# A change to a kernel

A Trainium2 kernel in raw Bass. Each change is traced through the code before it is run; then its result is given, and at the end why.

## The inputs

From the reference program:

~~~python
kernel_name = 'mk_gnn_resnorm_d2_gnn_r8_2eb014'
~~~

The reference program's inputs, by name, type and shape:

~~~text
x: float32 [6250, 128]
src: int32 [106250]
dst: int32 [106250]
edge_attr_128: float32 [106250, 128]
L0_gnn_W_msg_w: float32 [128, 256]
L0_gnn_W_msg_b: float32 [128]
L0_gnn_W_app_w: float32 [128, 256]
L0_gnn_W_app_b: float32 [128]
L1_gnn_W1: float32 [256, 128]
L1_gnn_b1: float32 [128]
L1_gnn_W2: float32 [128, 1]
L1_gnn_b2: float32 [1]
L1_gnn_gamma: float32 [128]
L1_gnn_beta: float32 [128]
~~~

## The kernel

This version passes the check below. Parts that the changes do not touch are left out, as marked.

~~~python
import concourse.bass as bass
from concourse import mybir
from contextlib import ExitStack
F32 = mybir.dt.float32
BF16 = mybir.dt.bfloat16
I32 = mybir.dt.int32
ALU = mybir.AluOpType
ACT = mybir.ActivationFunctionType
AX_X = mybir.AxisListType.X
E, N, D = 106250, 6250, 128
P = 128
TILES = 8
GE = P * TILES
G = -(-E // GE)
# ... lines 15 to 17 left out
SLOTS = 4
TURNS = G // SLOTS
W = 128
NB = G // 2
BN = -(-N // NB)
NPAD = NB * BN
LAST_BN = N - (NB - 1) * BN
BASE_MAX = NPAD - W
EPS = 1e-5
NO_NODE = 30000
DMA = 16
LAG0 = 4
LN0_STEPS, LN1_STEPS = 6, 10
# ... lines 31 to 38 stand in the diff
        return ctx.enter_context(nc.sbuf_tensor(name, shape, dt))
    def sem(name):
        return ctx.enter_context(nc.semaphore(name))
    def sems(name, n):
        return [sem(f"{name}{k}") for k in range(n)]
    with ctx:
        table = nc.dram_tensor("table", (NPAD, 2 * D), F32, kind="Internal").ap()
        q_parts = nc.dram_tensor("q_parts", (NPAD, 3 * D), BF16, kind="Internal").ap()
        rel_rows = nc.dram_tensor("rel_rows", (G, GE), BF16, kind="Internal").ap()
        src_g = src[0:FULL * GE].rearrange("(g p j) -> g p j", p=P, j=TILES)
        dst_g = dst[0:FULL * GE].rearrange("(g p j) -> g p j", p=P, j=TILES)
        edge_g = edge[0:FULL * GE, :].rearrange("(g p j) d -> g p (j d)", p=P, j=TILES)
# ... lines 51 to 57 left out
        ones = sb("ones", [P, P])
        iota_w = sb("iota_w", [P, W])
        iota_i = sb("iota_i", [P, W], I32)
        iota_pi = sb("iota_pi", [P, 1], I32)
        iota_p = sb("iota_p", [P, 1])
# ... lines 63 to 74 left out
        high = sb("high", [G, 1])
        base = sb("base", [G, 1])
        floor_i = sb("floor_i", [G, 1], I32)
        floor = sb("floor", [G, 1])
        spread = sb("spread", [G, 1])
        fits = sb("fits", [G, 2])
        ok = sb("ok", [G, 1])
        base_l = sb("base_l", [G, P])
        base_bc = sb("base_bc", [P, G])
        base_i = sb("base_i", [1, G], I32)
        ok_i = sb("ok_i", [1, 1], I32)
        no_node = sb("no_node", [P, TILES], I32)
        src_slot = sb("src_slot", [P, SLOTS, TILES], I32)
        dst_slot = sb("dst_slot", [P, SLOTS, TILES], I32)
# ... lines 89 to 95 stand in the diff
        x_blk = sb("x_blk", [BN, 2, D])
        n_x = sb("n_x", [D, 2, BN])
        n_e = sb("n_e", [D, 2, BN])
        n_deg = sb("n_deg", [1, 2, BN])
        hsT = sb("hsT", [D, 2, BN])
# ... lines 101 to 114 left out
        rel_bc = sb("rel_bc", [P, SLOTS, GE], BF16)
        ST = sb("ST", [P, SLOTS, TILES, P], BF16)
# ... lines 117 to 126 left out
        ps_agg = [bank("ps_agg0"), bank("ps_agg1")]
# ... lines 128 to 132 left out
        src_in0, dst_in, edge_in, gath0 = sems("src_in0_", 4), sems("dst_in", 4), sems("edge_in", 4), sems("gath0_", 4)
        pad_in = sem("pad_in")
        rel_done, s_ready, sum_ready, agg0, acc0 = (sem(n) for n in ("rel_done", "s_ready", "sum_ready", "agg0", "acc0"))
# ... lines 136 to 141 left out
        src_in1, gath1, row_in, q_in = sems("src_in1_", 4), sems("gath1_", 4), sems("row_in", 4), sems("q_in", 4)
        st_ready, h_done, dot_done, sig_done, sw_ready, agg1, acc1 = (
            sem(n) for n in ("st_ready", "h_done", "dot_done", "sig_done", "sw_ready", "agg1", "acc1"))
# ... lines 145 to 148 left out
        with pro as block:
            @block.sync
            def _(sp):
                sp.wait_ge(memset_ok, 1)
                sp.dma_start(dst_nat[0:FULL, :], dst[0:FULL * GE].rearrange("(g e) -> g e", e=GE)).then_inc(ld_dst, DMA)
                sp.dma_start(dst_nat[FULL:G, 0:REST], dst[FULL * GE:E].rearrange("(g e) -> g e", g=1)).then_inc(ld_dst, DMA)
# ... lines 155 to 165 left out
            def _(pool):
                nc.gpsimd.iota(iota_i[:, :], pattern=[[1, W]], base=0, channel_multiplier=0).then_inc(iota_ok, 1)
# ... lines 168 to 170 left out
                nc.gpsimd.affine_select(out=ident[:, :], in_=ident[:, :], compare_op=ALU.not_equal, fill=1.0, base=0,
                                        pattern=[[-1, P]], channel_multiplier=1).then_inc(ident_ok, 1)
            @block.vector
            def _(dve):
# ... lines 175 to 184 left out
                nc.vector.tensor_scalar(floor_i[:, :], iota_pi[0:G, :], 1, None, ALU.arith_shift_right).then_inc(memset_ok, 1)
# ... lines 186 to 191 left out
                nc.vector.tensor_reduce(high[:, :], dst_f[:, :], AX_X, ALU.max).then_inc(dve_pro, 1)
# ... lines 193 to 195 left out
                nc.vector.tensor_scalar(rel_nat[:, :], dst_f[:, :], base[:, 0:1], None, ALU.subtract).then_inc(dve_pro, 1)
# ... lines 197 to 200 left out
                nc.vector.tensor_scalar(fits[:, 0:1], spread[:, :], float(W - 1), None, ALU.is_le).then_inc(dve_pro, 1)
# ... lines 202 to 210 left out
            def _(pe):
# ... lines 212 to 217 left out
                nc.tensor.matmul(ps4[2][:, 0:1], ones[0:1, :], b2_row[:, :], start=True, stop=True).then_inc(pe_pro, 1)
                pe.wait_ge(dve_pro, 7)
                nc.tensor.matmul(ps_agg[0][:, 0:G], base_l[:, :], ident[0:G, 0:G], start=True, stop=True)
                nc.tensor.matmul(ps_agg[1][0:1, 0:1], ok[:, :], ones[0:G, 0:1], start=True, stop=True).then_inc(pe_pro, 1)
# ... lines 222 to 252 left out
        def pe_products0(pe, b, v, turn):
            a, c = ps4[2 * v], ps4[2 * v + 1]
            pe.wait_ge(cut, b + 1)
            pe.wait_ge(x_in[v], DMA * (turn + 1))
            if there(b - 2):
                pe.wait_ge(q_steps, b - 1)
                pe.wait_ge(p_cp, b - 1)
            nc.tensor.matmul(a[:, 0:BN], waT, n_x[:, v, :], start=True, stop=False)
            nc.tensor.matmul(a[:, 0:BN], wbT, n_e[:, v, :], start=False, stop=False)
            nc.tensor.matmul(a[:, 0:BN], b_msg_row, n_deg[:, v, :], start=False, stop=True)
            nc.tensor.transpose(a[:, D:D + BN], x_blk[:, v, :], ident[0:BN, 0:BN])
            nc.tensor.matmul(c[0:BN, 3 * D:3 * D + 1], n_deg[:, v, :], ones[0:1, 0:1], start=True, stop=True).then_inc(prod, 1)
# ... lines 265 to 270 left out
        def pe_mix0(pe, b, v):
            c = ps4[2 * v + 1]
            pe.wait_ge(prod_cp, b + 1)
            nc.tensor.matmul(c[0:BN, 0:D], hsT[:, v, :], wdT, start=True, stop=True)
            nc.tensor.matmul(c[0:BN, D:2 * D], xT[:, v, :], wcT, start=True, stop=False)
            nc.tensor.matmul(c[0:BN, D:2 * D], ones[0:1, 0:BN], b_app_row, start=False, stop=True).then_inc(mix, 1)
        def dve_norm0(dve, b, v):
# ... lines 278 to 285 left out
            nc.vector.tensor_tensor(z[:, v, :], z[:, v, :], c[0:BN, D:2 * D], ALU.add).then_inc(ln0, 1)
            dve.wait_ge(ln0, LN0_STEPS * b + 2)
            nc.vector.scalar_tensor_tensor(y[:, v, :], z[:, v, :], 0.0, x_blk[:, v, :], ALU.max, ALU.add).then_inc(ln0, 1)
# ... lines 289 to 292 left out
        def pe_turn0(pe, b, v):
            pe.wait_ge(ln0, LN0_STEPS * (b + 1))
            nc.tensor.transpose(ps4[2 * v + 1][:, 2 * D:2 * D + BN], tab_blk[:, v, 0:D], ident[0:BN, 0:BN]).then_inc(x1_tr, 1)
# ... lines 296 to 300 left out
        def pe_pq0(pe, b, v):
            a, c = ps4[2 * v], ps4[2 * v + 1]
            pe.wait_ge(x1_cp, b + 1)
            nc.tensor.matmul(c[0:BN, 0:D], x1T[:, v, :], w1_sb[:, 0:D], start=True, stop=False)
            nc.tensor.matmul(c[0:BN, 0:D], ones[0:1, 0:BN], b1_row, start=False, stop=True)
            nc.tensor.matmul(a[0:BN, 3 * D:4 * D], x1T[:, v, :], w1_sb[:, D:2 * D], start=True, stop=True).then_inc(pq, 1)
        def dve_parts0(dve, b, v):
            q = ps4[2 * v][0:BN, 3 * D:4 * D]
            hi, mid, lo = (q_blk[:, v, k * D:(k + 1) * D] for k in range(3))
            dve.wait_ge(pq, b + 1)
            if there(b - 2):
                dve.wait_ge(tab_out[v], DMA * (b - v))
            nc.vector.tensor_copy(hi, q).then_inc(q_split, 1)
            dve.wait_ge(q_split, 3 * b + 1)
            nc.vector.tensor_tensor(q_rest[:, v, 0, :], q, hi, ALU.subtract).then_inc(q_split, 1)
            dve.wait_ge(q_split, 3 * b + 2)
            nc.vector.tensor_copy(mid, q_rest[:, v, 0, :]).then_inc(q_split, 1)
            dve.wait_ge(q_split, 3 * b + 3)
            nc.vector.tensor_tensor(lo, q_rest[:, v, 0, :], mid, ALU.subtract).then_inc(q_steps, 1)
        def act_rstd0(act, b, v):
            act_rstd(act, ln0, LN0_STEPS * b + 3, rstd0, b, v)
        def act_store0(act, b, v):
            act.wait_ge(pq, b + 1)
            if there(b - 2):
                act.wait_ge(tab_out[v], DMA * (b - v))
            nc.scalar.copy(tab_blk[:, v, D:2 * D], ps4[2 * v + 1][0:BN, 0:D]).then_inc(p_cp, 1)
            act.wait_ge(p_cp, b + 1)
# ... lines 328 to 334 stand in the diff
            sp.dma_start(x_blk[0:size, v, :], x[bass.ds(BN * b, size), :]).then_inc(x_in[v], DMA)
        def act_cut1(act, b, v):
            act.wait_ge(sum_tr, b)
            nc.scalar.copy(n_x[:, v, :], acc_x[:, bass.ds(BN * b, BN)]).then_inc(cut1, 1)
        def pe_turn1(pe, b, v):
            pe.wait_ge(cut1, b + 1)
            if there(b - 2):
                pe.wait_ge(ln1, LN1_STEPS * (b - 2) + 1)
            nc.tensor.transpose(ps_fin[v][0:BN, 0:D], n_x[:, v, :], ident[:, :]).then_inc(sum_tr, 1)
        def dve_norm1(dve, b, v, turn):
            at = LN1_STEPS * b
            dve.wait_ge(sum_tr, b + 1)
            dve.wait_ge(x1_in[v], DMA * (turn + 1))
            nc.vector.tensor_tensor(z[:, v, :], ps_fin[v][0:BN, 0:D], x_blk[:, v, :], ALU.add).then_inc(ln1, 1)
# ... lines 349 to 353 left out
            nc.vector.tensor_tensor(y[:, v, :], z[:, v, :], beta_bc[0:BN, :], ALU.add).then_inc(ln1, 1)
            dve.wait_ge(ln1, at + 6)
            nc.vector.tensor_tensor(z[:, v, :], y[:, v, :], x_blk[:, v, :], ALU.add).then_inc(ln1, 1)
            dve.wait_ge(ln1, at + 7)
            if there(b - 2):
                dve.wait_ge(fin_out[v], DMA // 2 * (b - v))
            norm_steps(dve, ln1, at + 7, rstd1, 2 * b + 1, v, z[:, v, :], fin[:, v, :])
        def act_rstd1(act, b, v):
            for k, after in enumerate((1, 7)):
                act_rstd(act, ln1, LN1_STEPS * b + after, rstd1, NB + 2 * b + k, v)
# ... lines 364 to 370 stand in the diff
        def accumulate(dve, psum_cols, into, at):
            return nc.vector.tensor_tensor(into[:, bass.ds(at, W)], into[:, bass.ds(at, W)], psum_cols, ALU.add)
        def tables_stored(eng):
            for v in range(2):
                eng.wait_ge(tab_out[v], NB * DMA)
        def weights(dve, u, g, first_bank):
            dve.wait_ge(h_done, g + 1)
# ... lines 378 to 383 left out
            nc.vector.tensor_scalar(expm1[:, u, :], expm[:, u, :], 1.0, None, ALU.add).then_inc(w_steps, 1)
# ... lines 385 to 390 left out
        def windowed():
            with nc.Block() as block:
                @block.sync
                def _(sp):
                    def load(i, u, last=False):
# ... lines 396 to 398 left out
                        if last:
                            sp.dma_start(src_slot[0:REST_P, u, :], src_rest).then_inc(src_in0[u], DMA)
                            sp.dma_start(src_slot[REST_P:REST_P + 1, u, 0:REST_J], src_end).then_inc(src_in0[u], DMA)
                        else:
                            sp.dma_start(src_slot[:, u, :], src_g[g]).then_inc(src_in0[u], DMA)
                        if there(i - 1):
                            sp.wait_ge(rel_done, g - SLOTS + 1)
                        if last:
                            sp.dma_start(dst_slot[:, u, :], no_node[:, :]).then_inc(pad_in, DMA)
                            sp.wait_ge(pad_in, DMA)
                            sp.dma_start(dst_slot[0:REST_P, u, :], dst_rest).then_inc(dst_in[u], DMA)
                            sp.dma_start(dst_slot[REST_P:REST_P + 1, u, 0:REST_J], dst_end).then_inc(dst_in[u], DMA)
                        else:
                            sp.dma_start(dst_slot[:, u, :], dst_g[g]).then_inc(dst_in[u], DMA)
                        if there(i - 1):
                            sp.wait_ge(agg0, g - SLOTS + 1)
                        if last:
                            sp.dma_start(ring[0:REST_P, u, GE:2 * GE], edge_rest).then_inc(edge_in[u], DMA)
# ... lines 417 to 424 stand in the diff
                        for u in range(SLOTS):
# ... lines 426 to 439 stand in the diff
                            nc.gpsimd.indirect_dma_start(
                                out=ring[:, u, j * D:(j + 1) * D], out_offset=None, in_=x,
                                in_offset=bass.IndirectOffsetOnAxis(ap=src_slot[:, u, j:j + 1], axis=0),
                            ).then_inc(gath0[u], DMA)
                    for n in range(2 * SLOTS):
                        gather(*divmod(n, SLOTS))
                    with pool.Fori(2, TURNS - 1) as i:
                        for u in range(SLOTS):
                            gather(i, u)
                    for u in range(SLOTS):
                        gather(TURNS - 1, u)
                @block.vector
                def _(dve):
                    def sums(i, u):
                        g = SLOTS * i + u
                        at = dve.value_load(base_i[0:1, bass.ds(g, 1)], min_val=0, max_val=BASE_MAX)
                        dve.wait_ge(agg0, g + 1)
                        if there(g - 1):
                            dve.wait_ge(acc0, g)
                        ps = ps_agg[u % 2]
# ... lines 460 to 491 stand in the diff
                        for u in range(SLOTS):
                            step(i, u)
# ... lines 494 to 499 stand in the diff
                    dve_parts0(dve, NB - 1, 1)
                    dve.wait_ge(cut, NB)
                    nc.vector.memset(acc_x[:, :], 0.0).then_inc(cleared, 1)
                @block.tensor
                def _(pe):
                    def summed(u, at, lhs_at):
                        for j in range(TILES):
                            nc.tensor.matmul(ps_agg[u % 2][:, at:at + W],
                                             ring[:, u, lhs_at + j * D:lhs_at + (j + 1) * D], S[:, u, j, :],
                                             start=j == 0, stop=j == TILES - 1)
                    def step(i, u):
                        g = SLOTS * i + u
                        b, v = 2 * i + u // 2 - 2, u // 2
                        pe.wait_ge(gath0[u], TILES * DMA * (i + 1))
                        pe.wait_ge(s_ready, g + 1)
# ... lines 515 to 538 stand in the diff
                        for u in range(SLOTS):
# ... lines 540 to 545 stand in the diff
                        phase(NB - 1, 1)
                @block.scalar
# ... lines 548 to 568 stand in the diff
                        phase(act, NB - 1, 1)
                    tables_stored(act)
            with nc.Block() as block:
                @block.sync
                def _(sp):
                    def load(i, u, last=False):
                        g = SLOTS * i + u
                        if there(i - 1):
                            sp.wait_ge(gath1[u], TILES * DMA * i)
                        if last:
                            sp.dma_start(src_slot[0:REST_P, u, :], src_rest).then_inc(src_in1[u], DMA)
                            sp.dma_start(src_slot[REST_P:REST_P + 1, u, 0:REST_J], src_end).then_inc(src_in1[u], DMA)
                        else:
                            sp.dma_start(src_slot[:, u, :], src_g[g]).then_inc(src_in1[u], DMA)
                        if there(i - 1):
                            wait_apart(sp, st_ready, g - SLOTS + 1)
                        sp.dma_start(rel_bc[:, u, :], rel_rows[bass.ds(g, 1), :].to_broadcast([P, GE])).then_inc(row_in[u], DMA)
                        at = sp.value_load(base_i[0:1, bass.ds(g, 1)], min_val=0, max_val=BASE_MAX)
# ... lines 587 to 594 stand in the diff
                        for u in range(SLOTS):
# ... lines 596 to 609 stand in the diff
                            nc.gpsimd.indirect_dma_start(
                                out=ring[:, u, 2 * j * D:2 * (j + 1) * D], out_offset=None, in_=table,
                                in_offset=bass.IndirectOffsetOnAxis(ap=src_slot[:, u, j:j + 1], axis=0),
                            ).then_inc(gath1[u], DMA)
                    for n in range(2 * SLOTS):
                        gather(*divmod(n, SLOTS))
                    with pool.Fori(2, TURNS - 1) as i:
                        for u in range(SLOTS):
                            gather(i, u)
                    for u in range(SLOTS):
                        gather(TURNS - 1, u)
                @block.vector
                def _(dve):
                    def sums(i, u):
                        g = SLOTS * i + u
                        at = dve.value_load(base_i[0:1, bass.ds(g, 1)], min_val=0, max_val=BASE_MAX)
                        dve.wait_ge(agg1, g + 1)
# ... lines 627 to 650 stand in the diff
                        weights(dve, u, g, 2 * (u % 2))
                        if there(i - 1):
                            dve.wait_ge(agg1, g - SLOTS + 1)
                        for j in range(TILES):
# ... lines 655 to 666 stand in the diff
                @block.tensor
                def _(pe):
                    def pre_activation(i, u):
                        g = SLOTS * i + u
                        pe.wait_ge(gath1[u], TILES * DMA * (i + 1))
                        pe.wait_ge(q_in[u], DMA * (i + 1))
                        pe.wait_ge(st_ready, g + 1)
                        if there(g - 2):
                            pe.wait_ge(dot_done, g - 1)
                        for j in range(TILES):
                            cols = ps4[2 * (u % 2) + j // 4][:, (j % 4) * D:(j % 4 + 1) * D]
                            nc.tensor.matmul(cols, ident[:, :], ring[:, u, (2 * j + 1) * D:(2 * j + 2) * D], start=True, stop=False)
                            for k in range(3):
                                last = nc.tensor.matmul(cols, ST[:, u, j, :], q_win[:, u, k * D:(k + 1) * D],
                                                        start=False, stop=k == 2)
                        last.then_inc(h_done, 1)
# ... lines 683 to 691 left out
                    def step(i, u):
                        b, v = 2 * i + u // 2 - 2, u // 2
                        pre_activation(i, u)
                        if u % 2 == 1 and there(b):
                            pe_turn1(pe, b, v)
                        before = back(i, u, 1)
                        if there(before[0]):
                            summed(*before)
# ... lines 700 to 708 left out
                def _(act):
                    def step(i, u):
                        b, v = 2 * i + u // 2 - 2, u // 2
                        if u % 2 == 1 and there(b):
                            act.wait_ge(acc1, 2 * b + LAG0)
                            act_cut1(act, b, v)
                        before = back(i, u, 1)
                        if there(before[0]):
                            exp_logit(act, before[1], SLOTS * before[0] + before[1])
                        if u % 2 == 1 and there(b):
                            act_rstd1(act, b, v)
                            act_store1(act, b, v)
# ... lines 721 to 726 left out
                    act.wait_ge(acc1, G)
# ... lines 728 to 733 left out
                    for v in range(2):
                        act.wait_ge(fin_out[v], DMA * NB // 2)
        def general():
# ... lines 737 to 740 left out
            def blocks(eng, step):
                for v in range(2):
                    step(v, v, 0)
                with eng.Fori(1, NB // 2 - 1) as t:
                    for v in range(2):
                        step(2 * t + v, v, t)
                for v in range(2):
                    step(NB - 2 + v, v, NB // 2 - 1)
            def load_indices(sp, g, last, acc, src_in):
                sp.wait_ge(acc, WINDOWS * g + 1)
                if last:
                    sp.dma_start(src_slot[0:REST_P, 0, :], src_rest).then_inc(src_in, DMA)
                    sp.dma_start(src_slot[REST_P:REST_P + 1, 0, 0:REST_J], src_end).then_inc(src_in, DMA)
                    sp.dma_start(dst_slot[:, 0, :], no_node[:, :]).then_inc(pad_in, DMA)
                    sp.wait_ge(pad_in, DMA if acc is acc0 else 2 * DMA)
                    sp.dma_start(dst_slot[0:REST_P, 0, :], dst_rest).then_inc(dst_in[0], DMA)
                    sp.dma_start(dst_slot[REST_P:REST_P + 1, 0, 0:REST_J], dst_end).then_inc(dst_in[0], DMA)
                else:
                    sp.dma_start(src_slot[:, 0, :], src_g[g]).then_inc(src_in, DMA)
                    sp.dma_start(dst_slot[:, 0, :], dst_g[g]).then_inc(dst_in[0], DMA)
            def start_windows(dve, g, last, groups_before):
                dve.wait_ge(dst_in[0], DMA * (groups_before + g + 1 + last))
                nc.vector.tensor_scalar(rel[:, 0:TILES], dst_slot[:, 0, :], float(W), None, ALU.add).then_inc(rel_done, 1)
            def next_window(dve, n):
                dve.wait_ge(rel_done, n)
                nc.vector.tensor_scalar(rel[:, 0:TILES], rel[:, 0:TILES], float(-W), None, ALU.add).then_inc(rel_done, 1)
                dve.wait_ge(rel_done, n + 1)
            REL_STEPS = WINDOWS + 1
            L1_REL = G * REL_STEPS
            with nc.Block() as block:
                @block.sync
                def _(sp):
                    def step(g, last):
                        load_indices(sp, g, last, acc0, src_in0[0])
                        if last:
                            sp.dma_start(ring[0:REST_P, 0, GE:2 * GE], edge_rest).then_inc(edge_in[0], DMA)
                            sp.dma_start(ring[REST_P:REST_P + 1, 0, GE:GE + REST_J * D], edge_end).then_inc(edge_in[0], DMA)
                        else:
                            sp.dma_start(ring[:, 0, GE:2 * GE], edge_g[g]).then_inc(edge_in[0], DMA)
                    groups(sp, step)
                @block.gpsimd
                def _(pool):
                    def step(g, last):
                        wait_apart(pool, src_in0[0], DMA * (g + 1 + last))
                        wait_apart(pool, acc0, WINDOWS * g + 1)
                        for j in range(TILES):
                            nc.gpsimd.indirect_dma_start(
                                out=ring[:, 0, j * D:(j + 1) * D], out_offset=None, in_=x,
                                in_offset=bass.IndirectOffsetOnAxis(ap=src_slot[:, 0, j:j + 1], axis=0),
                            ).then_inc(gath0[0], DMA)
                    groups(pool, step)
                @block.vector
                def _(dve):
                    def step(g, last):
                        start_windows(dve, g, last, 0)
                        with dve.Fori(0, WINDOWS) as k:
# ... lines 797 to 800 left out
                            done.then_inc(s_ready, 1)
                            dve.wait_ge(s_ready, n + 1)
                            nc.vector.tensor_reduce(S_sum[:, 0, :], S[:, 0, :, :].rearrange("p j w -> p w j"), AX_X,
                                                    ALU.add).then_inc(sum_ready, 1)
                            dve.wait_ge(agg0, n + 1)
# ... lines 806 to 808 left out
                            accumulate(dve, ps_agg[0][0:1, 2 * W:3 * W], acc_deg, W * k).then_inc(acc0, 1)
# ... lines 810 to 812 left out
                def _(pe):
                    def step(g, last):
                        pe.wait_ge(gath0[0], TILES * DMA * (g + 1))
                        wait_apart(pe, edge_in[0], DMA * (g + 1 + last))
                        with pe.Fori(0, WINDOWS) as k:
                            n = WINDOWS * g + k
                            pe.wait_ge(s_ready, n + 1)
                            pe.wait_ge(acc0, n + 1)
                            for at, lhs_at in ((0, 0), (W, GE)):
                                for j in range(TILES):
                                    nc.tensor.matmul(ps_agg[0][:, at:at + W], ring[:, 0, lhs_at + j * D:lhs_at + (j + 1) * D],
                                                     S[:, 0, j, :], start=j == 0, stop=j == TILES - 1)
                            pe.wait_ge(sum_ready, n + 1)
                            nc.tensor.matmul(ps_agg[0][0:1, 2 * W:3 * W], ones[:, 0:1], S_sum[:, 0, :], start=True,
                                             stop=True).then_inc(agg0, 1)
                    groups(pe, step)
# ... lines 829 to 835 stand in the diff
                        dve_norm0(dve, b, v)
                        dve_parts0(dve, b, v)
                    blocks(dve, step)
                @block.tensor
                def _(pe):
                    def step(b, v, t):
                        pe_products0(pe, b, v, t)
                        pe_mix0(pe, b, v)
                        pe_turn0(pe, b, v)
                        pe_pq0(pe, b, v)
                    blocks(pe, step)
                @block.scalar
                def _(act):
                    def step(b, v, t):
                        act_cut0(act, b, v)
                        act_products0(act, b, v)
                        act_rstd0(act, b, v)
                        act_turn0(act, b, v)
                        act_store0(act, b, v)
                    act.wait_ge(acc0, WINDOWS * G + 1)
                    blocks(act, step)
                    tables_stored(act)
            with nc.Block() as block:
                @block.sync
                def _(sp):
                    def step(g, last):
                        load_indices(sp, g, last, acc1, src_in1[0])
                        if last:
                            sp.dma_start(dst_slot[0:REST_P, 1, :], dst_rest).then_inc(row_in[0], DMA)
                            sp.dma_start(dst_slot[REST_P:REST_P + 1, 1, 0:REST_J], dst_end).then_inc(row_in[0], DMA)
                        else:
                            sp.dma_start(dst_slot[:, 1, :], dst_g[g]).then_inc(row_in[0], DMA)
                    groups(sp, step)
                @block.gpsimd
                def _(pool):
                    def step(g, last):
                        wait_apart(pool, src_in1[0], DMA * (g + 1 + last))
                        wait_apart(pool, row_in[0], DMA * (g + 1 + last))
                        wait_apart(pool, acc1, WINDOWS * g + 1)
                        for j in range(TILES):
                            nc.gpsimd.indirect_dma_start(
                                out=ring[:, 0, 2 * j * D:2 * (j + 1) * D], out_offset=None, in_=table,
                                in_offset=bass.IndirectOffsetOnAxis(ap=src_slot[:, 0, j:j + 1], axis=0),
                            ).then_inc(gath1[0], DMA)
                            nc.gpsimd.indirect_dma_start(
                                out=q_rows[:, 3 * j * D:3 * (j + 1) * D], out_offset=None, in_=q_parts,
                                in_offset=bass.IndirectOffsetOnAxis(ap=dst_slot[:, 1, j:j + 1], axis=0),
                            ).then_inc(gath1[1], DMA)
                    groups(pool, step)
                @block.vector
                def _(dve):
                    def step(g, last):
# ... lines 888 to 890 left out
                        with dve.Fori(0, WINDOWS) as k:
# ... lines 892 to 899 left out
                            accumulate(dve, ps_agg[0][:, 0:W], acc_x, W * k).then_inc(acc1, 1)
# ... lines 901 to 903 left out
                def _(pe):
                    def step(g, last):
# ... lines 906 to 914 left out
                        done.then_inc(h_done, 1)
# ... lines 916 to 927 left out
            with nc.Block() as block:
# ... lines 929 to 938 left out
                def _(act):
                    def step(b, v, t):
                        act_cut1(act, b, v)
                        act_rstd1(act, b, v)
                        act_store1(act, b, v, LAST_BN if isinstance(b, int) and b == NB - 1 else BN)
                    act.wait_ge(acc1, WINDOWS * G + 1)
                    blocks(act, step)
                    for v in range(2):
                        act.wait_ge(fin_out[v], DMA * NB // 2)
# ... lines 948 to 968 left out
~~~

## The check

Each version is built for the chip and then run in the instruction-level simulator with its race detector on. The run must end, and the outputs must be finite and agree with the reference within bounds. A version can fail by a data race, a semaphore race, a deadlock, NaN or inf, wrong values, a read of memory that it has not written, or a refusal by the build. The simulator fills memory that was never written with NaN and refuses most reads of bytes that still belong to an earlier tile.

## Change 1, to the kernel above

~~~diff
--- before.py
+++ after.py
@@ -31,8 +31,12 @@
 WINDOWS = -(-NPAD // W)
 def back(i, u, d):
     return i + (u - d) // SLOTS, (u - d) % SLOTS
+def ahead(i, u):
+    return i + (u + 1) // SLOTS, (u + 1) % SLOTS
 def there(i):
     return not isinstance(i, int) or i >= 0
+def is_last(i, u):
+    return isinstance(i, int) and SLOTS * i + u == G - 1
 def build(nc, x, src, dst, edge, w_msg, b_msg, w_app, b_app, w1, b1, w2, b2, gamma, beta, out):
     ctx = ExitStack()
     def sb(name, shape, dt=F32):
@@ -89,7 +93,7 @@
         rel = sb("rel", [P, G * TILES])
         ring = sb("ring", [P, SLOTS, 2 * GE])
         S = sb("S", [P, SLOTS, TILES, W])
-        S_sum = sb("S_sum", [P, 2, W])
+        S_sum = sb("S_sum", [P, SLOTS, W])
         acc_x = sb("acc_x", [D, WINDOWS * W])
         acc_e = sb("acc_e", [D, WINDOWS * W])
         acc_deg = sb("acc_deg", [1, WINDOWS * W])
@@ -328,7 +332,7 @@
             act.wait_ge(q_steps, b + 1)
             act.dma_start(table[bass.ds(BN * b, BN), :], tab_blk[:, v, :]).then_inc(tab_out[v], DMA)
             act.dma_start(q_parts[bass.ds(BN * b, BN), :], q_blk[:, v, :]).then_inc(tab_out[v], DMA)
-        def sp_x_block(sp, b, v, turn, size=BN):
+        def sp_x_block(sp, b, v, size=BN):
             if there(b - 2):
                 wait_apart(sp, ln0, LN0_STEPS * (b - 2) + 3)
                 sp.wait_ge(prod, b - 1)
@@ -364,7 +368,7 @@
         def act_store1(act, b, v, size=BN):
             act.wait_ge(ln1, LN1_STEPS * (b + 1))
             act.dma_start(out[bass.ds(BN * b, size), :], fin[0:size, v, :]).then_inc(fin_out[v], DMA)
-        def sp_x1_block(sp, b, v, size=BN):
+        def sp_x1_block(sp, b, v):
             if there(b - 2):
                 sp.wait_ge(ln1, LN1_STEPS * (b - 2) + 7)
             sp.dma_start(x_blk[:, v, :], table[bass.ds(BN * b, BN), 0:D]).then_inc(x1_in[v], DMA)
@@ -417,8 +421,9 @@
                             sp.dma_start(ring[REST_P:REST_P + 1, u, GE:GE + REST_J * D], edge_end).then_inc(edge_in[u], DMA)
                         else:
                             sp.dma_start(ring[:, u, GE:2 * GE], edge_g[g]).then_inc(edge_in[u], DMA)
-                        if u % 2 == 1:
-                            sp_x_block(sp, 2 * i + u // 2, u // 2, i, LAST_BN if last else BN)
+                        b, v = 2 * i + u // 2 - 1, 1 - u // 2
+                        if u % 2 == 1 and there(b):
+                            sp_x_block(sp, b, v)
                     for n in range(2 * SLOTS):
                         load(*divmod(n, SLOTS))
                     with sp.Fori(2, TURNS - 1) as i:
@@ -426,14 +431,12 @@
                             load(i, u)
                     for u in range(SLOTS):
                         load(TURNS - 1, u, last=u == SLOTS - 1)
+                    sp_x_block(sp, NB - 1, 1, LAST_BN)
                 @block.gpsimd
                 def _(pool):
                     def gather(i, u):
                         g = SLOTS * i + u
-                        if isinstance(i, int) and i == TURNS - 1 and u == SLOTS - 1:
-                            pool.wait_ge(src_in0[u], DMA * (i + 2))
-                        else:
-                            pool.wait_ge(src_in0[u], DMA * (i + 1))
+                        pool.wait_ge(src_in0[u], DMA * (i + 1 + is_last(i, u)))
                         if there(i - 1):
                             wait_apart(pool, agg0, g - SLOTS + 1)
                         for j in range(TILES):
@@ -460,32 +463,33 @@
                         accumulate(dve, ps[:, 0:W], acc_x, at)
                         accumulate(dve, ps[:, W:2 * W], acc_e, at)
                         accumulate(dve, ps[0:1, 2 * W:3 * W], acc_deg, at).then_inc(acc0, 1)
+                    def one_hots(i, u):
+                        g = SLOTS * i + u
+                        dve.wait_ge(dst_in[u], DMA * (i + 1 + is_last(i, u)))
+                        nc.vector.tensor_scalar(rel[:, bass.ds(TILES * g, TILES)], dst_slot[:, u, :],
+                                                base_bc[:, bass.ds(g, 1)], None, ALU.subtract).then_inc(rel_done, 1)
+                        dve.wait_ge(rel_done, g + 1)
+                        if there(i - 1):
+                            dve.wait_ge(agg0, g - SLOTS + 1)
+                        for j in range(TILES):
+                            last = nc.vector.tensor_scalar(S[:, u, j, :], iota_w[:, :],
+                                                           rel[:, bass.ds(TILES * g + j, 1)], None, ALU.is_equal)
+                        last.then_inc(s_ready, 1)
+                        dve.wait_ge(s_ready, g + 1)
+                        nc.vector.tensor_reduce(S_sum[:, u, :], S[:, u, :, :].rearrange("p j w -> p w j"), AX_X,
+                                                ALU.add).then_inc(sum_ready, 1)
                     def step(i, u):
-                        g = SLOTS * i + u
-                        if not (isinstance(i, int) and i == TURNS):
-                            if isinstance(i, int) and i == TURNS - 1 and u == SLOTS - 1:
-                                dve.wait_ge(dst_in[u], DMA * (i + 2))
-                            else:
-                                dve.wait_ge(dst_in[u], DMA * (i + 1))
-                            nc.vector.tensor_scalar(rel[:, bass.ds(TILES * g, TILES)], dst_slot[:, u, :],
-                                                    base_bc[:, bass.ds(g, 1)], None, ALU.subtract).then_inc(rel_done, 1)
-                            dve.wait_ge(rel_done, g + 1)
-                            if there(i - 1):
-                                dve.wait_ge(agg0, g - SLOTS + 1)
-                            for j in range(TILES):
-                                last = nc.vector.tensor_scalar(S[:, u, j, :], iota_w[:, :],
-                                                               rel[:, bass.ds(TILES * g + j, 1)], None, ALU.is_equal)
-                            last.then_inc(s_ready, 1)
-                            dve.wait_ge(s_ready, g + 1)
-                            nc.vector.tensor_reduce(S_sum[:, u % 2, :], S[:, u, :, :].rearrange("p j w -> p w j"), AX_X,
-                                                    ALU.add).then_inc(sum_ready, 1)
+                        if not is_last(i, u):
+                            one_hots(*ahead(i, u))
                         before = back(i, u, 1)
                         if there(before[0]):
                             sums(*before)
                         b, v = 2 * i + u // 2 - 2, u // 2
+                        if u % 2 == 0 and there(b - 1):
+                            dve_parts0(dve, b - 1, 1 - v)
                         if u % 2 == 1 and there(b):
                             dve_norm0(dve, b, v)
-                            dve_parts0(dve, b, v)
+                    one_hots(0, 0)
                     for n in range(2 * SLOTS):
                         step(*divmod(n, SLOTS))
                     with dve.Fori(2, TURNS - 1) as i:
@@ -494,6 +498,7 @@
                     for u in range(SLOTS):
                         step(TURNS - 1, u)
                     sums(TURNS - 1, SLOTS - 1)
+                    dve_parts0(dve, NB - 3, 1)
                     dve_norm0(dve, NB - 2, 0)
                     dve_norm0(dve, NB - 1, 1)
                     dve_parts0(dve, NB - 2, 0)
@@ -515,24 +520,19 @@
                         if there(g - 2):
                             pe.wait_ge(acc0, g - 1)
                         summed(u, 0, 0)
-                        if there(b):
-                            if u % 2 == 0:
-                                pe_products0(pe, b, v, i - 1)
-                            else:
-                                pe_turn0(pe, b, v)
-                        if isinstance(i, int) and i == TURNS - 1 and u == SLOTS - 1:
-                            pe.wait_ge(edge_in[u], DMA * (i + 2))
-                        else:
-                            pe.wait_ge(edge_in[u], DMA * (i + 1))
+                        if u % 2 == 0 and there(b - 1):
+                            pe_pq0(pe, b - 1, 1 - v)
+                        if u % 2 == 0 and there(b):
+                            pe_products0(pe, b, v, i - 1)
+                        pe.wait_ge(edge_in[u], DMA * (i + 1 + is_last(i, u)))
                         summed(u, W, GE)
                         pe.wait_ge(sum_ready, g + 1)
-                        nc.tensor.matmul(ps_agg[u % 2][0:1, 2 * W:3 * W], ones[:, 0:1], S_sum[:, u % 2, :], start=True,
+                        nc.tensor.matmul(ps_agg[u % 2][0:1, 2 * W:3 * W], ones[:, 0:1], S_sum[:, u, :], start=True,
                                          stop=True).then_inc(agg0, 1)
-                        if there(b):
-                            if u % 2 == 0:
-                                pe_mix0(pe, b, v)
-                            else:
-                                pe_pq0(pe, b, v)
+                        if u % 2 == 0 and there(b):
+                            pe_mix0(pe, b, v)
+                        if u % 2 == 1 and there(b):
+                            pe_turn0(pe, b, v)
                     for n in range(2 * SLOTS):
                         step(*divmod(n, SLOTS))
                     with pe.Fori(2, TURNS - 1) as i:
@@ -540,6 +540,7 @@
                             step(i, u)
                     for u in range(SLOTS):
                         step(TURNS - 1, u)
+                    pe_pq0(pe, NB - 3, 1)
                     for phase in (lambda b, v: pe_products0(pe, b, v, TURNS - 1), lambda b, v: pe_mix0(pe, b, v),
                                   lambda b, v: pe_turn0(pe, b, v), lambda b, v: pe_pq0(pe, b, v)):
                         phase(NB - 2, 0)
@@ -548,21 +549,21 @@
                 def _(act):
                     def step(i, u):
                         b, v = 2 * i + u // 2 - 2, u // 2
-                        if not there(b):
-                            return
-                        if u % 2 == 0:
+                        if u % 2 == 0 and there(b):
                             act.wait_ge(acc0, 2 * b + LAG0)
                             act_cut0(act, b, v)
                             act_products0(act, b, v)
-                        else:
+                        if u % 2 == 0 and there(b - 1):
+                            act_store0(act, b - 1, 1 - v)
+                        if u % 2 == 1 and there(b):
                             act_rstd0(act, b, v)
                             act_turn0(act, b, v)
-                            act_store0(act, b, v)
                     for n in range(2 * SLOTS):
                         step(*divmod(n, SLOTS))
                     with act.Fori(2, TURNS) as i:
                         for u in range(SLOTS):
                             step(i, u)
+                    act_store0(act, NB - 3, 1)
                     act.wait_ge(acc0, G)
                     for phase in (act_cut0, act_products0, act_rstd0, act_turn0, act_store0):
                         phase(act, NB - 2, 0)
@@ -587,8 +588,9 @@
                         if there(i - 1):
                             sp.wait_ge(h_done, g - SLOTS + 1)
                         sp.dma_start(q_win[:, u, :], q_parts[bass.ds(at, W), :]).then_inc(q_in[u], DMA)
-                        if u % 2 == 1:
-                            sp_x1_block(sp, 2 * i + u // 2, u // 2)
+                        b, v = 2 * i + u // 2 - 1, 1 - u // 2
+                        if u % 2 == 1 and there(b):
+                            sp_x1_block(sp, b, v)
                     for n in range(2 * SLOTS):
                         load(*divmod(n, SLOTS))
                     with sp.Fori(2, TURNS - 1) as i:
@@ -596,14 +598,12 @@
                             load(i, u)
                     for u in range(SLOTS):
                         load(TURNS - 1, u, last=u == SLOTS - 1)
+                    sp_x1_block(sp, NB - 1, 1)
                 @block.gpsimd
                 def _(pool):
                     def gather(i, u):
                         g = SLOTS * i + u
-                        if isinstance(i, int) and i == TURNS - 1 and u == SLOTS - 1:
-                            pool.wait_ge(src_in1[u], DMA * (i + 2))
-                        else:
-                            pool.wait_ge(src_in1[u], DMA * (i + 1))
+                        pool.wait_ge(src_in1[u], DMA * (i + 1 + is_last(i, u)))
                         if there(i - 1):
                             wait_apart(pool, agg1, g - SLOTS + 1)
                         for j in range(TILES):
@@ -627,24 +627,24 @@
                         if there(g - 1):
                             dve.wait_ge(acc1, g)
                         accumulate(dve, ps_agg[u % 2][:, 0:W], acc_x, at).then_inc(acc1, 1)
+                    def one_hots(i, u):
+                        g = SLOTS * i + u
+                        dve.wait_ge(row_in[u], DMA * (i + 1))
+                        if there(i - 1):
+                            dve.wait_ge(h_done, g - SLOTS + 1)
+                        nc.vector.tensor_scalar(ST[:, u, :, :].rearrange("w j p -> w p j"),
+                                                rel_bc[:, u, :].rearrange("w (p j) -> w p j", j=TILES),
+                                                iota_p[:, 0:1], None, ALU.is_equal).then_inc(st_ready, 1)
                     def step(i, u):
-                        g = SLOTS * i + u
-                        tail = isinstance(i, int) and i == TURNS
-                        i2, u2 = back(i, u, 2)
-                        if there(i2):
-                            sums(i2, u2)
-                        if not tail:
-                            dve.wait_ge(row_in[u], DMA * (i + 1))
-                            if there(i - 1):
-                                dve.wait_ge(h_done, g - SLOTS + 1)
-                            nc.vector.tensor_scalar(ST[:, u, :, :].rearrange("w j p -> w p j"),
-                                                    rel_bc[:, u, :].rearrange("w (p j) -> w p j", j=TILES),
-                                                    iota_p[:, 0:1], None, ALU.is_equal).then_inc(st_ready, 1)
-                        i1, u1 = back(i, u, 1)
-                        if there(i1):
-                            weigh(i1, u1)
+                        if not is_last(i, u):
+                            one_hots(*ahead(i, u))
+                        two_before, before = back(i, u, 2), back(i, u, 1)
+                        if there(two_before[0]):
+                            sums(*two_before)
+                        if there(before[0]):
+                            weigh(*before)
                         b, v = 2 * i + u // 2 - 2, u // 2
-                        if u % 2 == 1 and there(b) and not tail:
+                        if u % 2 == 1 and there(b):
                             dve_norm1(dve, b, v, i - 1)
                     def weigh(i, u):
                         g = SLOTS * i + u
@@ -655,12 +655,16 @@
                             last = nc.vector.tensor_scalar(S[:, u, j, :], iota_w[:, :], rel[:, bass.ds(TILES * g + j, 1)],
                                                            weight[:, u, j:j + 1], ALU.is_equal, ALU.mult)
                         last.then_inc(sw_ready, 1)
+                    one_hots(0, 0)
                     for n in range(2 * SLOTS):
                         step(*divmod(n, SLOTS))
-                    with dve.Fori(2, TURNS) as i:
+                    with dve.Fori(2, TURNS - 1) as i:
                         for u in range(SLOTS):
                             step(i, u)
-                    step(TURNS, 0)
+                    for u in range(SLOTS):
+                        step(TURNS - 1, u)
+                    sums(TURNS - 1, SLOTS - 2)
+                    weigh(TURNS - 1, SLOTS - 1)
                     sums(TURNS - 1, SLOTS - 1)
                     dve_norm1(dve, NB - 2, 0, TURNS - 1)
                     dve_norm1(dve, NB - 1, 1, TURNS - 1)
@@ -829,7 +833,7 @@
             with nc.Block() as block:
                 @block.sync
                 def _(sp):
-                    blocks(sp, lambda b, v, t: sp_x_block(sp, b, v, t, LAST_BN if isinstance(b, int) and b == NB - 1 else BN))
+                    blocks(sp, lambda b, v, t: sp_x_block(sp, b, v, LAST_BN if isinstance(b, int) and b == NB - 1 else BN))
                 @block.vector
                 def _(dve):
                     def step(b, v, t):
~~~

### Trace

1. Hunks in order, with G=104, TURNS=26, NB=52, BN=121, LAST_BN=79.
 - New helpers `ahead` and `is_last`.
 - `S_sum` goes from 2 to SLOTS entries.
 - `sp_x_block` loses `turn`; `sp_x1_block` loses `size`.
 - SP layer 0: the x block is loaded two groups later (`x_blk`, `x_in`).
 - Pool: `src_in0` wait through `is_last`.
 - DVE layer 0: `one_hots` runs one group ahead (`rel`, `S`, `S_sum`); `dve_parts0` moves to the next even step; tail gains `dve_parts0(NB-3, 1)`.
 - PE layer 0: `pe_pq0` goes to the next even step, `pe_turn0` after the `agg0` increment; tail gains `pe_pq0(NB-3, 1)`.
 - ACT layer 0: `act_store0` goes to the next even step; tail gains one.
 - Layer 1: SP x1 block later, Pool wait, DVE `one_hots` ahead, DVE tail rewritten.
 - General path: one call signature.

2. Helpers. `is_last(25,3)`: 4·25+3=103=G-1, true. Waits become 16·27: slot 3 receives 25 single DMAs and then two (`dst_rest`, `dst_end`), so 27 increments of 16. `src_in0`, `edge_in` and `src_in1` count the same way. Inside Fori `i` is not an int, so false; the Fori ends at i=24, whose `ahead(24,3)` is (25,0), not last. Counts agree.

3. `S_sum[:, u, :]`, all four entries. Group g+1 writes S and S_sum slot (u+1)%4 while DVE is at step g. Can PE still be reading group g-3 there? The wait is `agg0, g - SLOTS + 1` with g+1 in place of g, so agg0≥g-2, meaning groups 0..g-3 are done, and that increment sits on the matmul that reads S_sum. The edge is full; with two S_sum entries it would not have been. For i=0 nothing is waited on and nothing precedes; (1,0) waits agg0≥1. Growth is 1 KiB per partition; the total cannot be formed because allocations are left out.

4. Same-engine hazards in `one_hots`: `rel` is written, then `dve.wait_ge(rel_done, g + 1)`, then used as a scalar; S is written, then `s_ready` is waited before the reduce. The Trainium skill's Vector engine page warns that the DRAIN does not protect a read-after-write; both waits are there. Each group owns its own rel columns.

5. Can the reordered DVE stream deadlock at one_hots(g+1)? It needs agg0≥g-2, i.e. PE through group g-3. That needs acc0≥g-4, one_hots(g-3), and cut, norm and parts from DVE steps ≤g-3. All earlier. sums(g-1) at DVE step g needs PE group g-1: on an even u PE waits cut, whose ACT wait is acc0≥2b+4. At (i,0), b=2i-2 gives 4i, the own group number, met by sums(g-2) at DVE step g-1. At (i,2), b=2i-1 gives 4i+2, again the group number. No cycle.

6. SP x block. (0,1): b=-1, skipped. (0,3): b=0, v=0. (1,1): b=1, v=1. (i,1): b=2i-1, v=1; (i,3): b=2i, v=0. Last (25,3): b=50, then `sp_x_block(sp, NB - 1, 1, LAST_BN)` is 51. So 26 loads per v. PE uses b=2i-1 at (i,2) with turn i-1, wait 16·i, which is the i-th v=1 load; b=2i-2 at (i,0) was loaded at (i-1,3). Blocking: load at (i,1) waits ln0 of block 2i-3, at DVE step (i-1,3), which itself begins with one_hots(i,0). Does that need a later SP load? No, dst of (i,0) is issued before (i,1). At (i,3) block 2i-2 is normed at DVE (i,1), whose one_hots(i,2) needs dst of (i,2), also issued before. Closed. The rows 79..120 at b=51 hold block 49's values, written.

7. One block through the new pipeline, middle trip i=10. PE (10,0): pq0(17, v=1), products0(18, v=0), agg0, mix0(18). PE (10,1): agg0, turn0(18). PE (10,2): pq0(18), products0(19). ACT (10,0): cut0(18), products0(18), store0(17); (10,1): rstd0, turn0(18). DVE (10,0): one_hots(10,1), sums(9,3), parts0(17); (10,1): one_hots(10,2), sums(10,0), norm0(18).
 pq0(17) needs x1_cp≥18, from ACT turn0(17) at (9,3), needing PE turn0(17) at (9,3), needing norm0(17) at DVE (9,3). All earlier. parts0(17) needs pq≥18; PE (10,0) reaches it after summed, needing one_hots(10,0) from DVE (9,3) and acc0≥39 from sums group 38 at (9,3). store0(17) then needs q_steps≥18, after sums(9,3) let cut0(18) run. No cycle.

8. PSUM banks. pq0(17) writes ps4[2], ps4[3]; products0(18) writes ps4[0], ps4[1]. DVE reads ps4[2] and ACT ps4[3] for block 17. Could products0(19), banks 2 and 3, begin too early? It now follows block 17's late reads: `pe.wait_ge(q_steps, b - 1)` and p_cp, both 18, cover blocks 0..17. The PSUM page's bank×quadrant collision rule is met by those two waits. pq0 itself writes c while ACT might read the transpose; x1_cp closes.

9. Buffers under the delay. x1T[v] is rewritten by turn0(b+2), at ACT two steps after store0(b), which waited pq≥b+1. q_blk is guarded by `tab_out[v]`. The write of tab_blk columns 0:D by norm0 is in lines left out; parts0 of the same block comes after norm0, so it cannot have been the guard before, and the verdict does not lean on it.

10. First Fori trip, i=2, u=0: parts0 and store0 run with b-1=1, v=1 as an expression, so `there(b - 2)` is true although no block -1 exists. Wait value: DMA·(b-v)=16·(1-1)=0. Is that negative or never met? It is 0 and holds at once. The unrolled trips cover blocks 0 only for parts ((1,2): b-1=0). products0 at i=2 has b=2, so wait q_steps≥1, fine.

11. Tail layer 0. DVE (25,0) parts0(47), (25,2) parts0(48), norm0(49) at (25,3), then sums(25,3), parts0(49), norms 50, 51, parts. PE: turn0(49) at (25,3), pq0(49), products0(50), with cut≥51 from ACT after store0(49) and acc0≥104, met by sums(25,3). products0(51) wants q_steps≥50 and p_cp≥50, both given by block 49. Every block once, in order.

12. Layer 1. one_hots(g+1) at DVE step g waits h_done≥g-2 before overwriting ST slot (u+1)%4: group g-3 is read, closed. PE pre_activation(g) needs st_ready≥g+1, from step g-1, and dot_done from weigh(g-2) at step g-1. sums(g-2) at step g needs agg1 of g-2, at PE step g-1. turn1 at (i,1) needs acc1≥4i through ACT: sums of group 4i-1 run at DVE (i,1) before weigh, and agg1 for it is at PE (i,0). No cycle.
 x1 block: (i,1) b=2i-1 waits ln1 step 7 of block 2i-3, at DVE (i-1,3), needing row of (i,0), issued earlier; (i,3) needs DVE (i,1), row of (i,2), earlier. DVE reads 2i-1 at (i,3) with 16·i: i-th load. At i=2 the threshold is 10·1+7, fine. Tail: steps through (25,3) give sums ≤(25,1), weigh ≤(25,2); then sums(25,2), weigh(25,3), sums(25,3): the old order.

13. General path: the one printed caller of `sp_x_block` is adapted. The general caller of `sp_x1_block` is in lines left out; its dropped `size` was unused in the body.

14. Weighing: no fault was found. The riskiest access is products0(b) into ps4 banks still being read late for block b-2; `q_steps` and `p_cp` ≥ b-1 close it. Second is the S/S_sum write ahead, closed by agg0. Forecast: passes, with residual doubt for unseen lines.

Verdict before the run: it passes the check (chance of passing: 88 in 100).

### Result

The version passed the check.

## Why change 1 passed

A near version deadlocked:

~~~text
DeadlockException: Deadlock detected!
simulate(): machine quiescent with 12 timeline(s) still parked — deadlock:
  Core 0: DVE waits for SP, SP waits for DVE.
  The program has branches, so an instruction said to be still to come may never run.
  Core 0: DVE is stuck at I-982 (TensorScalarPtr, kernel.py:467): dst_in2 (Sem115) is 16 and must be >= 32. SP I-202 (DMACopy, kernel.py:416) would add 16, but comes 3 instructions after I-196, where SP is stuck; 2 more instructions would add to it.
[cut]
~~~

From that version to this one (the hunks that bear on the fault; 5 others are left out):

~~~diff
--- before.py
+++ after.py
@@ -422,6 +422,7 @@
                         else:
                             sp.dma_start(ring[:, u, GE:2 * GE], edge_g[g]).then_inc(edge_in[u], DMA)
-                        if u % 2 == 1:
-                            sp_x_block(sp, 2 * i + u // 2, u // 2, i, LAST_BN if last else BN)
+                        b, v = 2 * i + u // 2 - 1, 1 - u // 2
+                        if u % 2 == 1 and there(b):
+                            sp_x_block(sp, b, v)
                     for n in range(2 * SLOTS):
                         load(*divmod(n, SLOTS))
@@ -587,6 +589,7 @@
                             sp.wait_ge(h_done, g - SLOTS + 1)
                         sp.dma_start(q_win[:, u, :], q_parts[bass.ds(at, W), :]).then_inc(q_in[u], DMA)
-                        if u % 2 == 1:
-                            sp_x1_block(sp, 2 * i + u // 2, u // 2)
+                        b, v = 2 * i + u // 2 - 1, 1 - u // 2
+                        if u % 2 == 1 and there(b):
+                            sp_x1_block(sp, b, v)
                     for n in range(2 * SLOTS):
                         load(*divmod(n, SLOTS))
~~~

The easiest place to break was SP's in-order queue. DVE now runs `one_hots(*ahead(i, u))` before the norm of the same step, so the norm at (i,1) waits behind the dst load of (i,2).

In the near version SP issued `sp_x_block(sp, 2 * i + u // 2, u // 2, ...)` at (1,1): block 2, waiting through `ln0` for block 0's norm at DVE (1,1). DVE was held there by one_hots(1,2). The message fits: `dst_in2` is 16 and must be >= 32, which is 16·(1+1), and the DMA that would add 16 comes 3 instructions after SP's stuck I-196. That I-196 is the `ln0` wait is likely; the message does not name it.

Now `b, v = 2 * i + u // 2 - 1, 1 - u // 2` gives block 1 at (1,1), with no wait because `there(-1)` is false. Block 2 moves to (1,3), after dst of (1,2) is issued. In general, the x load at (i,3) waits for the norm at DVE (i,1), which needs only dst up to (i,2).

Layer 1 had the same cycle through `row_in` and `ln1`, cured the same way; its failure was not run. The rule, from the code and the message: a wait must not precede, on its queue, the load its own signaller needs.

On a chip. No chip run of this version is shown, and a pass in the simulator leaves that open.

The trace in hindsight. Step 6 decided it: it tested both odd loads against the dst load that DVE's one-ahead work needs; step 12 did so for layer 1.

Step 5 holds when read with its own g: the PE group there is g-1, so acc0≥4i is acc0≥g-1, which sums(g-2) at DVE step g-1 meets. Step 7 agrees.

Step 9 is false in "two steps after store0(b)": store0(17) is at (10,0) and turn0(19) at (10,3), three steps. Its x1T claim rests on left-out lines, as does the tab_blk guard it marks.

The pass settles these doubts for the simulator's check only.

To carry over. When one engine's work is moved a group ahead of a signal, recheck every in-order queue that waits for that signal before issuing the load the moved work needs; shift that wait behind the load, in each phase that repeats the pattern.
